# A change to a kernel

A Trainium2 kernel in Tile. Each change is traced through the code before it is run; then its result is given, and at the end why.

## The inputs

The reference program's inputs, by name, type and shape:

~~~text
L0_attn_x: float32 [16, 1024, 256]
L0_attn_ln_gamma: float32 [256]
L0_attn_ln_beta: float32 [256]
L0_attn_Wq: float32 [256, 256]
L0_attn_bq: float32 [256]
L0_attn_Wk: float32 [256, 256]
L0_attn_bk: float32 [256]
L0_attn_Wv: float32 [256, 256]
L0_attn_bv: float32 [256]
L0_attn_Wo: float32 [256, 256]
L0_attn_bo: float32 [256]
L0_ffn_combine_weights: float32 [2048, 8]
L0_ffn_top_idx: int32 [512, 8]
L0_ffn_W1: float32 [8, 256, 1024]
L0_ffn_b1: float32 [8, 1024]
L0_ffn_W2: float32 [8, 1024, 256]
L0_ffn_b2: float32 [8, 256]
L0_c: float32 [16, 256]
L0_wmod: float32 [256, 1536]
~~~

## The kernel

This version passes the check below. Parts that the changes do not touch are left out, as marked.

~~~python
from contextlib import ExitStack
import numpy as np
import concourse.bass as bass
import concourse.tile as tile
from concourse import mybir
from concourse.bass import ts
from concourse.masks import make_identity
from concourse._compat import with_exitstack
F32 = mybir.dt.float32
BF16 = mybir.dt.bfloat16
F32R = mybir.dt.float32r
I32 = mybir.dt.int32
# ... lines 13 to 15 left out
P = 128
EPS = 1e-5
# ... lines 18 to 20 left out
@with_exitstack
def adaln_block_kernel(
    ctx: ExitStack,
    tc: tile.TileContext,
    x: bass.AP,
    ln_gamma: bass.AP,
    ln_beta: bass.AP,
    Wq: bass.AP,
    bq: bass.AP,
    Wk: bass.AP,
    bk: bass.AP,
    Wv: bass.AP,
    bv: bass.AP,
    Wo: bass.AP,
    bo: bass.AP,
    combine: bass.AP,
    top_idx: bass.AP,
    W1: bass.AP,
    b1: bass.AP,
    W2: bass.AP,
    b2: bass.AP,
    cT: bass.AP,
    wmod: bass.AP,
    rope_cos: bass.AP,
    rope_sin: bass.AP,
    out: bass.AP,
):
    nc = tc.nc
    B, L, D = x.shape
    H = 16
    DH = D // H
    KC = D // P
    NT = L // P
    GH = 4
    NG = H // GH
    W = 32
    QC = 512
    NC = L // QC
    TC = QC // P
    scale = 1.0 / float(np.sqrt(DH))
    const = ctx.enter_context(tc.tile_pool(name="const", bufs=1))
    dram = ctx.enter_context(tc.tile_pool(name="dram", bufs=1, space=bass.MemoryType.DRAM))
    ident = const.tile([P, P], F32, name="ident")
    make_identity(nc, ident)
    eps = const.tile([P, NT], F32, name="eps")
    nc.vector.memset(eps, EPS)
    mhalf = const.tile([P, NT], F32, name="mhalf")
    nc.vector.memset(mhalf, -0.5)
    mod_a = dram.tile([B, 3 * D], F32, name="mod_a")
    mod_b = dram.tile([B, 3 * D], F32, name="mod_b")
    with tc.tile_pool(name="mod", bufs=1) as mp, tc.tile_pool(
        name="mod_ps", bufs=2, space=bass.MemoryType.PSUM
    ) as mps:
        c_sb = mp.tile([P, KC, B], F32, name="c_sb")
        nc.sync.dma_start(out=c_sb, in_=cT.rearrange("(k p) b -> p k b", p=P))
        wm = mp.tile([P, KC, 6 * D], F32, name="wm")
        nc.sync.dma_start(out=wm, in_=wmod.rearrange("(k p) n -> p k n", p=P))
        sg = mp.tile([P, KC, B], F32, name="sg")
        nc.scalar.activation(sg, c_sb, AF.Sigmoid)
        nc.vector.tensor_mul(sg, sg, c_sb)
        mod = mp.tile([B, 6 * D], F32, name="mod")
        for n in range(6 * D // 512):
            ps = mps.tile([B, 512], F32, name="ps")
            for k in range(KC):
                nc.tensor.matmul(
                    ps, lhsT=sg[:, k, :], rhs=wm[:, k, ts(n, 512)], start=(k == 0), stop=(k == KC - 1)
                )
            nc.scalar.copy(mod[:, ts(n, 512)], ps)
        for half, dst in ((0, mod_a), (1, mod_b)):
            o = half * 3 * D
            m3 = mod[:, o : o + 3 * D]
            sc, g = m3[:, D : 2 * D], m3[:, 2 * D : 3 * D]
            nc.vector.tensor_scalar_add(sc, sc, 1.0)
            sign = mp.tile([B, D], F32, name="sign")
            nc.vector.tensor_scalar(sign, g, 0.0, 2.0, ALU.is_ge, ALU.mult)
            nc.vector.tensor_scalar_add(sign, sign, -1.0)
            mag = mp.tile([B, D], F32, name="mag")
            nc.vector.tensor_mul(mag, g, sign)
            nc.vector.tensor_scalar_max(mag, mag, 0.25)
            nc.vector.tensor_mul(g, mag, sign)
# ... lines 101 to 106 stand in the diff
        ps_1 = actx.enter_context(tc.tile_pool(name="ps_1", bufs=1, space=bass.MemoryType.PSUM))
        wqk = wts.tile([P, KC, 2, 2, P], F32, name="wqk")
        bcol = wts.tile([P, 2, 2], F32, name="bcol")
        wv_sb = wts.tile([P, KC, D], F32, name="wv_sb")
        wo_sb = wts.tile([P, KC, D], F32, name="wo_sb")
        for dst, src in ((wv_sb, Wv), (wo_sb, Wo)):
            nc.sync.dma_start(out=dst, in_=src.rearrange("(k p) n -> p k n", p=P))
        bo_bc = wts.tile([P, D], F32, name="bo_bc")
        nc.sync.dma_start(out=bo_bc, in_=bo.partition_broadcast(P))
        bvc = wts.tile([P, KC], F32, name="bvc")
        nc.sync.dma_start(out=bvc, in_=bv.rearrange("(k p) -> p k", p=P))
        gam = wts.tile([P, KC], F32, name="gam")
        nc.sync.dma_start(out=gam, in_=ln_gamma)
        bet = wts.tile([P, KC], F32, name="bet")
        nc.sync.dma_start(out=bet, in_=ln_beta)
        cosT = wts.tile([P, L], F32, name="cosT")
        sinT = wts.tile([P, L], F32, name="sinT")
        with tc.tile_pool(name="tab", bufs=1) as tb:
            for n, (wsrc, bsrc) in enumerate(((Wq, bq), (Wk, bk))):
                raw = tb.tile([P, KC, D], F32, name=f"raw{n}", tag=f"raw{n}")
                nc.sync.dma_start(out=raw, in_=wsrc.rearrange("(k p) n -> p k n", p=P))
                for e in range(2):
                    nc.vector.tensor_copy(wqk[:, :, n, e, :], raw[:, :, e::2])
                nc.sync.dma_start(out=bcol[:, n, :], in_=bsrc.rearrange("(p e) -> p e", e=2))
            for dst, src, nm, o in ((cosT, rope_cos, "cos", 0), (sinT, rope_sin, "sin", 1)):
                tab = tb.tile([P, NT, DH], F32, name=f"tab_{nm}", tag=f"tab_{nm}")
                nc.sync.dma_start(out=tab, in_=src)
                for c in range(NC):
                    wide = tb.tile([P, TC, P], F32, name=f"wide_{nm}_{c}", tag="wide")
                    nc.vector.tensor_copy(
                        wide.rearrange("p t (h d) -> p t h d", d=HD),
                        tab[:, ts(c, TC), None, o::2].to_broadcast([P, TC, H, HD]),
                    )
                    pt = ps_1.tile([P, TC, P], F32, name=f"ptab_{nm}_{c}", tag="misc")
                    for i in range(TC):
                        nc.tensor.transpose(pt[:, i, :], wide[:, i, :], ident)
                    nc.scalar.copy(dst[:, ts(c, QC)], pt.rearrange("p t q -> p (t q)"))
        pbo = ps_1.tile([P, D], F32, name="pbo", tag="misc")
        for k in range(KC):
            nc.tensor.matmul(
                pbo,
                lhsT=bvc[:, k : k + 1].to_broadcast([P, P]),
                rhs=wo_sb[:, k, :],
                start=(k == 0),
                stop=(k == KC - 1),
            )
        nc.vector.tensor_tensor(bo_bc, pbo, bo_bc, ALU.add)
        two = actx.enter_context(tc.tile_pool(name="two", bufs=2))
        wk = actx.enter_context(tc.tile_pool(name="wk", bufs=2))
        identb = wts.tile([P, P], BF16, name="identb")
        nc.vector.tensor_copy(identb, ident)
        cmask = wts.tile([P, P], BF16, name="cmask")
        nc.gpsimd.memset(cmask, 0.0)
        nc.gpsimd.affine_select(
            out=cmask, in_=cmask, compare_op=ALU.is_ge, fill=NEG, base=0, pattern=[[-1, P]], channel_multiplier=1
        )
        v_tiles = []
        for n in range(2):
            t = wts.tile([P, NT, H * VW + W - VW], F32, name=f"v_pad{n}", tag=f"v_pad{n}")
            nc.gpsimd.memset(t, 0.0)
            nc.vector.memset(
                t[:, :, 0 : H * VW].rearrange("p t (h c) -> p t h c", c=VW)[:, :, :, DH : DH + 1], 1.0
            )
            v_tiles.append(t)
        RING = 4
        q_ring, k_ring = (
            [wts.tile([P, L], F32, name=f"{nm}o{n}", tag=f"{nm}o{n}") for n in range(RING)] for nm in "qk"
        )
        ops_d = [dram.tile([2, H, W, L], F32, name=f"ops{n}", tag=f"ops{n}") for n in range(2)]
        with tc.tile_pool(name="cst", bufs=1) as cp:
            zeros = cp.tile([P, L], F32, name="zeros")
            nc.vector.memset(zeros, 0.0)
            ones = cp.tile([H, L], F32, name="ones")
            nc.vector.memset(ones, 1.0)
            for d in ops_d:
                for n in range(2):
                    for r in range(DH, W):
                        one = n == 1 and r == DH
                        nc.sync.dma_start(out=d[n, :, r, :], in_=ones if one else zeros[0:H, :])
        max_d = [dram.tile([NC, GH, QC], F32, name=f"max{n}", tag=f"max{n}") for n in range(2)]
# ... lines 187 to 237 stand in the diff
                s["xnT", half] = wk.tile([P, KC, QC], F32, name=f"xnT_{b}_{half}", tag="xnT")
            pt = ps_1.tile([P, TC, P], F32, name=f"ptx_{b}_{half}_{k}", tag="misc")
            for i in range(TC):
                nc.tensor.transpose(pt[:, i, :], s["h", half][:, i, ts(k, P)], ident)
            nc.scalar.activation(
                s["xnT", half][:, k, :],
                pt.rearrange("p t q -> p (t q)"),
                AF.Identity,
# ... lines 246 to 259 stand in the diff
                    t, ps, bcol[:, n, e : e + 1], tab[:, ts(half, QC)], ALU.add, ALU.mult
                )
                s["rot", e, f] = t
            if e == 0:
                return
            first, second = s["rot", 0, 0], s["rot", 0, 1]
            nc.gpsimd.tensor_tensor(first, first, s["rot", 1, 1], ALU.subtract)
# ... lines 267 to 393 stand in the diff
                w = (c + 1) * QC - q0
                last = (c + 1) * TC - 1
                if j == 0:
                    acc[c] = ps_1.tile([P, QC], F32, name=f"o_{b}_{G}_{c}", tag="acc")
                for g in range(GH):
                    h = G * GH + g
                    nc.tensor.matmul(
                        acc[c][W * g : W * (g + 1), QC - w : QC],
                        lhsT=v[:, j, h * VW : h * VW + W],
                        rhs=ps[c, j][:, g, 0:w],
                        start=(j == 0),
                        stop=(j == last),
# ... lines 406 to 412 stand in the diff
                    pt = ps_1.tile([P, TC, P], F32, name=f"po_{b}_{G}_{c}", tag="misc")
                    for k in range(TC):
                        nc.tensor.transpose(pt[:, k, :], oT[:, ts(k, P)], ident)
# ... lines 416 to 430 stand in the diff
            s = S[b]
            oTs = {}
            def turn(c, k):
                if k == 0:
                    oTs[c] = wk.tile([P, KC, QC], F32, name=f"onT_{b}_{c}", tag="onT", bufs=1)
                pt = ps_1.tile([P, TC, P], F32, name=f"pn_{b}_{c}_{k}", tag="misc")
# ... lines 437 to 540 stand in the diff
    NF = FF // P
    NCT = C // P
    N = combine.shape[0]
    shift = L.bit_length() - 1
    assert L == 1 << shift
    idx_pool = ctx.enter_context(tc.tile_pool(name="idx_pool", bufs=1))
    fw = ctx.enter_context(tc.tile_pool(name="fw", bufs=2))
    fk = ctx.enter_context(tc.tile_pool(name="fk", bufs=2))
    fps = ctx.enter_context(tc.tile_pool(name="fps", bufs=2, space=bass.MemoryType.PSUM))
    idx = idx_pool.tile([P, NCT, E], I32, name="idx")
    nc.sync.dma_start(out=idx, in_=top_idx.rearrange("(t p) e -> p t e", p=P))
    bidx = idx_pool.tile([P, NCT, E], I32, name="bidx")
    nc.vector.tensor_single_scalar(bidx, idx, shift, ALU.arith_shift_right)
    widx = idx_pool.tile([P, NCT, E], I32, name="widx")
    nc.vector.tensor_scalar_min(widx, idx, float(N - 1))
    idxf = idx_pool.tile([P, NCT, E], F32, name="idxf")
    nc.vector.tensor_copy(idxf, idx)
    b1_sb = idx_pool.tile([P, E, NF], F32, name="b1_sb")
    nc.sync.dma_start(out=b1_sb, in_=b1)
    def gather(dst, table, index):
        nc.gpsimd.indirect_dma_start(
            out=dst,
            out_offset=None,
            in_=table,
            in_offset=bass.IndirectOffsetOnAxis(ap=index, axis=0),
        )
    xg = idx_pool.tile([P, E, NCT, D], F32, name="xg")
    for e in range(E):
        for t in range(NCT):
            gather(xg[:, e, t, :], out[:, :], idx[:, t, e : e + 1])
    for e in range(E):
        w1_sb = fw.tile([P, KC, FF], F32, name=f"w1_{e}", tag="w1")
        nc.sync.dma_start(out=w1_sb, in_=W1[e].rearrange("(k p) f -> p k f", p=P))
        w2_sb = fw.tile([P, NF, D], F32, name=f"w2_{e}", tag="w2")
        nc.sync.dma_start(out=w2_sb, in_=W2[e].rearrange("(k p) d -> p k d", p=P))
        b2_bc = fw.tile([P, D], F32, name=f"b2_{e}", tag="b2")
        nc.sync.dma_start(out=b2_bc, in_=b2[e].partition_broadcast(P))
        modg = fw.tile([P, NCT, 3 * D], F32, name=f"modg_{e}", tag="modg")
        cw = fw.tile([P, NCT, E], F32, name=f"cw_{e}", tag="cw")
        for t in range(NCT):
            gather(modg[:, t, :], mod_b[:, :], bidx[:, t, e : e + 1])
            gather(cw[:, t, :], combine[:, :], widx[:, t, e : e + 1])
        xe = xg[:, e, :, :]
        mv = fk.tile([P, NCT, 2], F32, name=f"fmv_{e}", tag="fmv")
        for t in range(NCT):
            st = fk.tile([P, 6], F32, name=f"fst_{e}_{t}", tag="fst")
            nc.vector.bn_stats(st, xe[:, t, :])
            nc.vector.bn_aggr(mv[:, t, :], st)
        rstd = fk.tile([P, NCT], F32, name=f"frstd_{e}", tag="frstd")
        nc.gpsimd.tensor_tensor(rstd, mv[:, :, 1], eps[:, :NCT], ALU.add)
        nc.gpsimd.tensor_tensor(rstd, rstd, mhalf[:, :NCT], ALU.pow)
        hn = fk.tile([P, NCT, D], F32, name=f"hn_{e}", tag="hn")
        for t in range(NCT):
            nc.vector.tensor_scalar(
                hn[:, t, :], xe[:, t, :], mv[:, t, 0:1], rstd[:, t : t + 1], ALU.subtract, ALU.mult
            )
        nc.vector.tensor_tensor(hn, hn, modg[:, :, D : 2 * D], ALU.mult)
        nc.vector.tensor_tensor(hn, hn, modg[:, :, 0:D], ALU.add)
        hT = fk.tile([P, KC, C], F32, name=f"hT_{e}", tag="hT")
        for k in range(KC):
            pt = fps.tile([P, NCT, P], F32, name=f"fpt_{e}_{k}", tag="fpt")
            for t in range(NCT):
                nc.tensor.transpose(pt[:, t, :], hn[:, t, ts(k, P)], ident)
            nc.vector.tensor_copy(hT[:, k, :], pt.rearrange("p t q -> p (t q)"))
        gT = fk.tile([P, NF, C], F32, name=f"gT_{e}", tag="gT")
        for f in range(NF):
            ph = fps.tile([P, C], F32, name=f"ph_{e}_{f}", tag="ph")
            for k in range(KC):
                nc.tensor.matmul(
                    ph, lhsT=w1_sb[:, k, ts(f, P)], rhs=hT[:, k, :], start=(k == 0), stop=(k == KC - 1)
                )
            nc.scalar.activation(
                gT[:, f, :], ph, AF.Gelu_apprx_tanh, bias=b1_sb[:, e, f : f + 1]
            )
        for t in range(NCT):
            po = fps.tile([P, D], F32, name=f"fo_{e}_{t}", tag="fo")
            for f in range(NF):
                nc.tensor.matmul(
                    po, lhsT=gT[:, f, ts(t, P)], rhs=w2_sb[:, f, :], start=(f == 0), stop=(f == NF - 1)
                )
            y = fk.tile([P, D], F32, name=f"fy_{e}_{t}", tag="fy")
            nc.vector.tensor_tensor(y, po, b2_bc, ALU.add)
            nc.vector.scalar_tensor_tensor(
                y, y, cw[:, t, e : e + 1], modg[:, t, 2 * D : 3 * D], ALU.mult, ALU.mult
            )
            pi = fps.tile([P, P], F32, name=f"pi_{e}_{t}", tag="fpt")
            nc.tensor.transpose(pi, idxf[:, t, e : e + 1].to_broadcast([P, P]), ident)
            same = fk.tile([P, P], F32, name=f"same_{e}_{t}", tag="same")
            nc.vector.tensor_scalar(same, pi, idxf[:, t, e : e + 1], None, ALU.is_equal)
            psum = fps.tile([P, D], F32, name=f"fs_{e}_{t}", tag="fs")
            nc.tensor.matmul(psum, lhsT=same, rhs=y, start=True, stop=True)
            cur = fk.tile([P, D], F32, name=f"cur_{e}_{t}", tag="cur")
            gather(cur, out[:, :], idx[:, t, e : e + 1])
            nc.vector.tensor_tensor(cur, psum, cur, ALU.add)
# ... lines 635 to 640 left out
def rope_tables(L, d):
# ... lines 642 to 644 left out
    a = (np.arange(L, dtype=np.float32)[:, None] * inv[None, :]).astype(np.float64)
    cos = np.repeat(np.cos(a), 2, axis=1)
    sin = np.stack([-np.sin(a), np.sin(a)], axis=-1).reshape(L, d)
    def tiled(t):
        return np.ascontiguousarray(t.astype(np.float32).reshape(L // P, P, d).transpose(1, 0, 2))
    return tiled(cos), tiled(sin)
def laid_out(inputs):
    a = {k: np.asarray(v) for k, v in inputs.items()}
    _, L, D = a["L0_attn_x"].shape
    E, FF = a["L0_ffn_b1"].shape
    cos, sin = rope_tables(L, 16)
# ... lines 656 to 677 left out
def build(arrays):
    import concourse.bacc as bacc
    nc = bacc.Bacc("TRN2", target_bir_lowering=False, num_devices=1)
    args = [
        nc.dram_tensor(n, v.shape, mybir.dt.from_np(v.dtype), kind="ExternalInput").ap()
        for n, v in arrays.items()
    ]
    B, L, D = arrays["in_x_dram"].shape
    args.append(nc.dram_tensor("out_0_dram", (B * L, D), F32, kind="ExternalOutput").ap())
# ... lines 687 to 694 left out
~~~

## The check

Each version is built for the chip and then run in the instruction-level simulator with its race detector on. The run must end, and the outputs must be finite and agree with the reference within bounds. A version can fail by a data race, a semaphore race, a deadlock, NaN or inf, wrong values, a read of memory that it has not written, or a refusal by the build. The simulator fills memory that was never written with NaN and refuses most reads of bytes that still belong to an earlier tile. Tile gives a tile its slot at its first write; tiles of one tag take their slots in the order in which the code first writes them, while other ready work may be reordered; a deadlock over slots is found when the kernel is built.

## Change 1, to the kernel above

~~~diff
--- before.py
+++ after.py
@@ -101,6 +101,14 @@
             nc.sync.dma_start(out=dst[:, :], in_=m3)
     VW = DH + 1
     HD = DH // 2
+    blocks = [(c, j) for c in range(NC) for j in range((c + 1) * TC)]
+    NS = len(blocks)
+    mid = TC
+    MAX_BLOCKS = (
+        [(i, 0) for i in range(TC - 1, -1, -1)]
+        + [(i, 0) for i in range(TC, NT)]
+        + [(i, 1) for i in range(NT - 1, TC - 1, -1)]
+    )
     with ExitStack() as actx:
         wts = actx.enter_context(tc.tile_pool(name="wts", bufs=1))
         ps_s = actx.enter_context(tc.tile_pool(name="ps_s", bufs=3, space=bass.MemoryType.PSUM))
@@ -187,51 +195,66 @@
         S = [dict() for _ in range(B)]
         def load(b):
             s = S[b]
-            s["x"] = two.tile([P, NT, D], F32, name=f"x_{b}", tag="x", bufs=3)
+            s["x"] = two.tile([P, NT, D], F32, name=f"x_{b}", tag="x", bufs=4)
             nc.sync.dma_start(out=s["x"], in_=x[b].rearrange("(t p) d -> p t d", p=P))
-            s["mod"] = two.tile([P, 3, D], F32, name=f"mod_{b}", tag="mod", bufs=3)
+            s["mod"] = two.tile([P, 3, D], F32, name=f"mod_{b}", tag="mod", bufs=4)
             nc.sync.dma_start(
                 out=s["mod"].rearrange("p a d -> p (a d)"),
                 in_=mod_a[b, :].partition_broadcast(P),
             )
-        def stats(src, name):
-            st = wk.tile([P, TC, 6], F32, name=f"st_{name}", tag=f"st_{name}")
-            mv = wk.tile([P, TC, 2], F32, name=f"mv_{name}", tag=f"mv_{name}")
-            for i in range(TC):
-                nc.vector.bn_stats(st[:, i, :], src[:, i, :])
-                nc.vector.bn_aggr(mv[:, i, :], st[:, i, :])
-            r = wk.tile([P, TC], F32, name=f"rstd_{name}", tag=f"rstd_{name}")
-            nc.gpsimd.tensor_tensor(r, mv[:, :, 1], eps[:, :TC], ALU.add)
-            nc.gpsimd.tensor_tensor(r, r, mhalf[:, :TC], ALU.pow)
-            return mv, r
-        def norm(dst, src, mv, rstd):
-            for i in range(TC):
-                nc.vector.tensor_scalar(
-                    dst[:, i, :], src[:, i, :], mv[:, i, 0:1], rstd[:, i : i + 1], ALU.subtract, ALU.mult
-                )
         def steps_h(b, half):
             s = S[b]
-            bc = [P, TC, D]
             mine = {}
-            def one():
-                mine["x"] = stats(s["x"][:, ts(half, TC), :], "x")
-            def two_():
-                h = wk.tile([P, TC, D], F32, name=f"h_{b}_{half}", tag="h")
-                s["h", half] = h
-                norm(h, s["x"][:, ts(half, TC), :], *mine["x"])
-                nc.gpsimd.tensor_tensor(h, h, s["mod"][:, 1:2, :].to_broadcast(bc), ALU.mult)
-                nc.gpsimd.tensor_tensor(h, h, s["mod"][:, 0:1, :].to_broadcast(bc), ALU.add)
-            def three():
+            def stat(of, i):
+                if i == 0:
+                    mine["st"] = wk.tile([P, TC, 6], F32, name=f"st_{of}_{b}_{half}", tag="st")
+                src = s["x"][:, half * TC + i, :] if of == "x" else s["h", half][:, i, :]
+                nc.vector.bn_stats(mine["st"][:, i, :], src)
+            def whole(of):
+                mv = wk.tile([P, TC, 2], F32, name=f"mv_{of}_{b}_{half}", tag="mv")
+                for i in range(TC):
+                    nc.vector.bn_aggr(mv[:, i, :], mine["st"][:, i, :])
+                mine["r"] = wk.tile([P, TC], F32, name=f"rstd_{of}_{b}_{half}", tag="rstd")
+                nc.vector.tensor_scalar(mine["r"], mv[:, :, 1], EPS, -0.5, ALU.add, ALU.pow)
+                mine["n"] = wk.tile([P, TC], F32, name=f"nmr_{of}_{b}_{half}", tag="nmr")
+                nc.vector.scalar_tensor_tensor(mine["n"], mv[:, :, 0], -1.0, mine["r"], ALU.mult, ALU.mult)
+            def norm(of, u):
+                if of == "x" and u == 0:
+                    s["h", half] = wk.tile([P, TC, D], F32, name=f"h_{b}_{half}", tag="h")
                 h = s["h", half]
-                mine["h"] = stats(h, "h")
-                xh = s["x"][:, ts(half, TC), :]
-                r = wk.tile([P, TC, D], F32, name=f"r_{b}_{half}", tag="r", bufs=1)
-                nc.gpsimd.tensor_tensor(r, h, bo_bc[:, None, :].to_broadcast(bc), ALU.add)
-                nc.gpsimd.tensor_tensor(r, r, s["mod"][:, 2:3, :].to_broadcast(bc), ALU.mult)
-                nc.gpsimd.tensor_tensor(xh, xh, r, ALU.add)
-            def four():
-                norm(s["h", half], s["h", half], *mine["h"])
-            return [one, two_, three, four]
+                for i in (2 * u, 2 * u + 1):
+                    nc.scalar.activation(
+                        h[:, i, :],
+                        s["x"][:, half * TC + i, :] if of == "x" else h[:, i, :],
+                        AF.Identity,
+                        bias=mine["n"][:, i : i + 1],
+                        scale=mine["r"][:, i : i + 1],
+                    )
+            def row(n):
+                return (bo_bc[:, None, :] if n is None else s["mod"][:, n : n + 1, :]).to_broadcast([P, 2, D])
+            def turn(u, n, op):
+                h = s["h", half][:, ts(u, 2), :]
+                nc.gpsimd.tensor_tensor(h, h, row(n), op)
+            def rest(u, n, op):
+                if n is None and u == 0:
+                    mine["rest"] = wk.tile([P, TC, D], F32, name=f"r_{b}_{half}", tag="r", bufs=1)
+                r = mine["rest"][:, ts(u, 2), :]
+                nc.gpsimd.tensor_tensor(r, s["h", half][:, ts(u, 2), :] if n is None else r, row(n), op)
+            def onto(u):
+                xh = s["x"][:, half * TC + 2 * u : half * TC + 2 * u + 2, :]
+                nc.gpsimd.tensor_tensor(xh, xh, mine["rest"][:, ts(u, 2), :], ALU.add)
+            return (
+                [lambda i=i: stat("x", i) for i in range(TC)]
+                + [lambda: whole("x")]
+                + [lambda u=u: norm("x", u) for u in range(2)]
+                + [lambda u=u: turn(u, 1, ALU.mult) for u in range(2)]
+                + [lambda u=u: turn(u, 0, ALU.add) for u in range(2)]
+                + [lambda i=i: stat("h", i) for i in range(TC)]
+                + [lambda: (whole("h"), rest(0, None, ALU.add))]
+                + [lambda: rest(1, None, ALU.add)]
+                + [lambda u=u: (norm("h", u), rest(u, 2, ALU.mult)) for u in range(2)]
+                + [lambda u=u: onto(u) for u in range(2)]
+            )
         def step_xT(b, half, k):
             s = S[b]
             if k == 0:
@@ -246,14 +269,17 @@
                 bias=bet[:, k : k + 1],
                 scale=gam[:, k : k + 1],
             )
-        def step_qk(b, half, n, e):
+        def step_qk(b, half, n, e, k):
             s = S[b]
             xt = s["xnT", half]
-            ps = ps_1.tile([P, QC], F32, name=f"pqk_{b}_{half}_{n}_{e}", tag="misc")
-            for k in range(KC):
-                nc.tensor.matmul(
-                    ps, lhsT=wqk[:, k, n, e, :], rhs=xt[:, k, :], start=(k == 0), stop=(k == KC - 1)
-                )
+            if k == 0:
+                s["ps"] = ps_1.tile([P, QC], F32, name=f"pqk_{b}_{half}_{n}_{e}", tag="misc")
+            ps = s["ps"]
+            nc.tensor.matmul(
+                ps, lhsT=wqk[:, k, n, e, :], rhs=xt[:, k, :], start=(k == 0), stop=(k == KC - 1)
+            )
+            if k < KC - 1:
+                return
             for f, tab in enumerate((cosT, sinT)):
                 t = wk.tile([P, QC], F32, name=f"rot_{b}_{half}_{n}_{e}_{f}", tag=f"rot{e}{f}")
                 nc.vector.scalar_tensor_tensor(
@@ -267,127 +293,135 @@
             nc.gpsimd.tensor_tensor(second, second, s["rot", 1, 0], ALU.add)
             for o, t in ((0, first), (HD, second)):
                 nc.sync.dma_start(out=ops_d[b % 2][n, :, o : o + HD, ts(half, QC)], in_=t)
-        def step_v(b, half, u):
+        def step_v(b, t):
             s = S[b]
-            xt = s["xnT", half]
-            pv = ps_1.tile([P, 2, D], F32, name=f"pv_{b}_{half}_{u}", tag="misc")
-            for i in range(2):
-                for k in range(KC):
-                    nc.tensor.matmul(
-                        pv[:, i, :],
-                        lhsT=xt[:, k, ts(2 * u + i, P)],
-                        rhs=wv_sb[:, k, :],
-                        start=(k == 0),
-                        stop=(k == KC - 1),
-                    )
-            t0 = half * TC + 2 * u
+            xt = s["xnT", t // TC]
+            if t % 2 == 0:
+                s["ps"] = ps_1.tile([P, 2, D], F32, name=f"pv_{b}_{t}", tag="misc")
+            pv = s["ps"]
+            for k in range(KC):
+                nc.tensor.matmul(
+                    pv[:, t % 2, :],
+                    lhsT=xt[:, k, ts(t % TC, P)],
+                    rhs=wv_sb[:, k, :],
+                    start=(k == 0),
+                    stop=(k == KC - 1),
+                )
+            if t % 2 == 0:
+                return
             nc.scalar.copy(
-                v_tiles[b % 2][:, t0 : t0 + 2, 0 : H * VW].rearrange("p t (h c) -> p t h c", c=VW)[
+                v_tiles[b % 2][:, t - 1 : t + 1, 0 : H * VW].rearrange("p t (h c) -> p t h c", c=VW)[
                     :, :, :, 0:DH
                 ],
                 pv.rearrange("p t (h d) -> p t h d", d=DH),
             )
         def prepare(b):
-            steps = []
-            for half in range(NC):
-                steps += [lambda half=half, k=k: step_xT(b, half, k) for k in range(KC)]
-                for n in range(2):
-                    steps += [lambda half=half, n=n, e=e: step_qk(b, half, n, e) for e in range(2)]
-            for half in range(NC):
-                steps += [lambda half=half, u=u: step_v(b, half, u) for u in range(TC // 2)]
-            return steps
-        def at(b, G):
+            return (
+                [[lambda half=half, k=k: step_xT(b, half, k) for k in range(KC)] for half in range(NC)],
+                [
+                    [
+                        lambda half=half, n=n, e=e, k=k: step_qk(b, half, n, e, k)
+                        for n in range(2)
+                        for e in range(2)
+                        for k in range(KC)
+                    ]
+                    for half in range(NC)
+                ],
+                [lambda t=t: step_v(b, t) for t in range(NT)],
+            )
+        def slot(b, G):
             return (b * NG + G) % RING
         def operands(b, G):
             src = ops_d[b % 2]
             for n, ring in enumerate((q_ring, k_ring)):
                 nc.sync.dma_start(
-                    out=ring[at(b, G)],
+                    out=ring[slot(b, G)],
                     in_=src[n, G * GH : (G + 1) * GH, :, :].rearrange("h d t -> (h d) t"),
                 )
         def maxima(b, G):
             mt = {}
-            q, k = q_ring[at(b, G)], k_ring[at(b, G)]
+            q, k = q_ring[slot(b, G)], k_ring[slot(b, G)]
             def block(i, c):
                 half = i // TC
                 if half not in mt:
                     mt[half] = wk.tile([P, half + 1, GH, TC], F32, name=f"mt_{b}_{G}_{half}", tag=f"mt{half}")
                 w = min(QC, (i + 1) * P - c * QC)
                 diag = c == half
-                sc = [
-                    ps_s.tile([P, 2, QC], F32, name=f"m_{b}_{G}_{i}_{c}_{pair}", tag="s") for pair in range(2)
-                ]
-                for h in range(GH):
-                    rows = slice(W * h, W * (h + 1))
-                    nc.tensor.matmul(
-                        sc[h // 2][:, h % 2, 0:w],
-                        lhsT=q[rows, ts(i, P)],
-                        rhs=k[rows, c * QC : c * QC + w],
-                        start=True,
-                        stop=not diag,
-                    )
-                if diag:
-                    for h in range(GH):
+                def products(pair):
+                    sc = ps_s.tile([P, 2, QC], F32, name=f"m_{b}_{G}_{i}_{c}_{pair}", tag="s")
+                    for hh in range(2):
+                        rows = slice(W * (2 * pair + hh), W * (2 * pair + hh + 1))
                         nc.tensor.matmul(
-                            sc[h // 2][:, h % 2, w - P : w], lhsT=identb, rhs=cmask, start=False, stop=True
+                            sc[:, hh, 0:w],
+                            lhsT=q[rows, ts(i, P)],
+                            rhs=k[rows, c * QC : c * QC + w],
+                            start=True,
+                            stop=not diag,
                         )
-                for pair in range(2):
+                    return sc
+                def rest(pair, sc):
+                    if diag:
+                        for hh in range(2):
+                            nc.tensor.matmul(
+                                sc[:, hh, w - P : w], lhsT=identb, rhs=cmask, start=False, stop=True
+                            )
                     nc.vector.tensor_reduce(
                         mt[half][:, c, 2 * pair : 2 * pair + 2, i % TC],
-                        sc[pair][:, :, 0:w],
+                        sc[:, :, 0:w],
                         AX.X,
                         ALU.max,
                         negate=True,
                     )
+                return products, rest
+            def both():
+                t = mt[1]
+                nc.vector.tensor_tensor(t[:, 0], t[:, 0], t[:, 1], ALU.min)
             def place(half):
-                t = mt[half]
-                if half:
-                    nc.vector.tensor_tensor(t[:, 0], t[:, 0], t[:, 1], ALU.min)
                 n = GH * TC
                 pt = ps_1.tile([n, P], F32, name=f"pm_{b}_{G}_{half}", tag="misc")
-                nc.tensor.transpose(pt, t[:, 0].rearrange("p h t -> p (h t)"), ident)
+                nc.tensor.transpose(pt, mt[half][:, 0].rearrange("p h t -> p (h t)"), ident)
                 mr = wk.tile([n, P], F32, name=f"mr_{b}_{G}_{half}", tag="mr")
                 nc.scalar.copy(mr, pt)
                 d = max_d[G % 2]
                 nc.sync.dma_start(out=d[half].rearrange("h (t p) -> (h t) p", p=P), in_=mr)
                 nc.sync.dma_start(out=q[DH::W, ts(half, QC)], in_=d[half])
-            units = [lambda i=i, c=c: block(i, c) for i in range(NT) for c in range(i // TC + 1)]
-            return units, place
+            units = [block(*u) for u in MAX_BLOCKS]
+            return units, both, place
         def attend(b, G):
             s = S[b]
             acc, ps = {}, {}
-            q, k = q_ring[at(b, G)], k_ring[at(b, G)]
+            q, k = q_ring[slot(b, G)], k_ring[slot(b, G)]
             def scores(c, j):
                 q0 = max(c * QC, j * P)
                 w = (c + 1) * QC - q0
-                sc = [
-                    ps_s.tile([P, 2, QC], F32, name=f"s_{b}_{G}_{c}_{j}_{pair}", tag="s") for pair in range(2)
-                ]
-                for h in range(GH):
-                    rows = slice(W * h, W * (h + 1))
-                    nc.tensor.matmul(
-                        sc[h // 2][:, h % 2, 0:w],
-                        lhsT=k[rows, ts(j, P)],
-                        rhs=q[rows, q0 : q0 + w],
-                        start=True,
-                        stop=True,
-                    )
-                p = wk.tile([P, GH, QC], F32, name=f"p_{b}_{G}_{c}_{j}", tag="p", bufs=3)
-                for pair in range(2):
-                    nc.scalar.activation(
-                        p[:, 2 * pair : 2 * pair + 2, 0:w], sc[pair][:, :, 0:w], AF.Exp, scale=scale
-                    )
-                if j * P >= c * QC:
-                    nc.gpsimd.affine_select(
-                        out=p[:, :, 0:P],
-                        in_=p[:, :, 0:P],
-                        compare_op=ALU.is_ge,
-                        fill=0.0,
-                        base=0,
-                        pattern=[[0, GH], [1, P]],
-                        channel_multiplier=-1,
-                    )
-                ps[c, j] = p
+                def products(pair):
+                    sc = ps_s.tile([P, 2, QC], F32, name=f"s_{b}_{G}_{c}_{j}_{pair}", tag="s")
+                    for hh in range(2):
+                        rows = slice(W * (2 * pair + hh), W * (2 * pair + hh + 1))
+                        nc.tensor.matmul(
+                            sc[:, hh, 0:w],
+                            lhsT=k[rows, ts(j, P)],
+                            rhs=q[rows, q0 : q0 + w],
+                            start=True,
+                            stop=True,
+                        )
+                    return sc
+                def rest(pair, sc):
+                    if pair == 0:
+                        ps[c, j] = wk.tile([P, GH, QC], F32, name=f"p_{b}_{G}_{c}_{j}", tag="p", bufs=3)
+                    p = ps[c, j]
+                    nc.scalar.activation(p[:, 2 * pair : 2 * pair + 2, 0:w], sc[:, :, 0:w], AF.Exp, scale=scale)
+                    if pair == 1 and j * P >= c * QC:
+                        nc.gpsimd.affine_select(
+                            out=p[:, :, 0:P],
+                            in_=p[:, :, 0:P],
+                            compare_op=ALU.is_ge,
+                            fill=0.0,
+                            base=0,
+                            pattern=[[0, GH], [1, P]],
+                            channel_multiplier=-1,
+                        )
+                return products, rest
             def values(c, j):
                 v = v_tiles[b % 2]
                 q0 = max(c * QC, j * P)
@@ -406,7 +440,7 @@
                     )
             def finish(c):
                 if G == 0:
-                    s["o", c] = wk.tile([P, TC, D], F32, name=f"o_{b}_{c}", tag=f"o{c}", bufs=1)
+                    s["o", c] = wk.tile([P, TC, D], F32, name=f"o_{b}_{c}", tag=f"o{c}")
                 oT = wk.tile([P, QC], F32, name=f"oT_{b}_{G}_{c}", tag="oT")
                 nc.scalar.copy(oT, acc[c])
                 def turn():
@@ -416,15 +450,12 @@
                     p4 = pt.rearrange("p t (g c) -> p t g c", c=W)
                     rden = wk.tile([P, TC, GH], F32, name=f"rden_{b}_{G}_{c}", tag="rden")
                     nc.vector.reciprocal(rden, p4[:, :, :, DH])
-                    for k in range(TC):
-                        nc.vector.tensor_tensor(
-                            s["o", c][:, k, G * GH * DH : (G + 1) * GH * DH].rearrange(
-                                "p (g d) -> p g d", d=DH
-                            ),
-                            p4[:, k, :, 0:DH],
-                            rden[:, k, :, None].to_broadcast([P, GH, DH]),
-                            ALU.mult,
-                        )
+                    nc.vector.tensor_tensor(
+                        s["o", c][:, :, G * GH * DH : (G + 1) * GH * DH].rearrange("p t (g d) -> p t g d", d=DH),
+                        p4[:, :, :, 0:DH],
+                        rden[:, :, :, None].to_broadcast([P, TC, GH, DH]),
+                        ALU.mult,
+                    )
                 return turn
             return scores, values, finish
         def project(b):
@@ -437,104 +468,136 @@
                 for i in range(TC):
                     nc.tensor.transpose(pt[:, i, :], s["o", c][:, i, ts(k, P)], ident)
                 nc.scalar.copy(oTs[c][:, k, :], pt.rearrange("p t q -> p (t q)"))
-            def out_(c, u):
-                t0 = c * TC + 2 * u
-                po = ps_1.tile([P, 2, D], F32, name=f"pw_{b}_{t0}", tag="misc")
-                for i in range(2):
-                    for k in range(KC):
-                        nc.tensor.matmul(
-                            po[:, i, :],
-                            lhsT=oTs[c][:, k, ts(2 * u + i, P)],
-                            rhs=wo_sb[:, k, :],
-                            start=(k == 0),
-                            stop=(k == KC - 1),
-                        )
+            def out_(c, t):
+                t0 = c * TC + t
+                if t % 2 == 0:
+                    s["pw"] = ps_1.tile([P, 2, D], F32, name=f"pw_{b}_{t0}", tag="misc")
+                po = s["pw"]
+                for k in range(KC):
+                    nc.tensor.matmul(
+                        po[:, t % 2, :],
+                        lhsT=oTs[c][:, k, ts(t, P)],
+                        rhs=wo_sb[:, k, :],
+                        start=(k == 0),
+                        stop=(k == KC - 1),
+                    )
+                if t % 2 == 0:
+                    return
                 y = wk.tile([P, 2, D], F32, name=f"y_{b}_{t0}", tag="y")
                 nc.vector.tensor_tensor(y, po, s["mod"][:, 2:3, :].to_broadcast([P, 2, D]), ALU.mult)
-                nc.gpsimd.tensor_tensor(y, y, s["x"][:, t0 : t0 + 2, :], ALU.add)
+                nc.gpsimd.tensor_tensor(y, y, s["x"][:, t0 - 1 : t0 + 1, :], ALU.add)
                 nc.sync.dma_start(
-                    out=out[b * L + t0 * P : b * L + (t0 + 2) * P, :].rearrange("(t p) d -> p t d", p=P),
+                    out=out[b * L + (t0 - 1) * P : b * L + (t0 + 1) * P, :].rearrange("(t p) d -> p t d", p=P),
                     in_=y,
                 )
             return [
-                [lambda c=c, k=k: turn(c, k) for k in range(KC)]
-                + [lambda c=c, u=u: out_(c, u) for u in range(TC // 2)]
+                ([lambda c=c, k=k: turn(c, k) for k in range(KC)], [lambda c=c, t=t: out_(c, t) for t in range(TC)])
                 for c in range(NC)
             ]
-        blocks = [(c, j) for c in range(NC) for j in range((c + 1) * TC)]
-        NS = len(blocks)
-        mid = TC
         extra = [[] for _ in range((B + 1) * NG * NS)]
         def spread(items, first, last):
             for n, item in enumerate(items):
                 extra[first + n * (last - first) // len(items)].append(item)
+        pairs = [G * NS + n for G in range(NG) for n in (2, mid + 2, mid + 4, mid + 6)]
+        def doubles(items, first):
+            for n, item in enumerate(items):
+                extra[first[n // 2] + n % 2].append(item)
         order = actx.enter_context(tc.manual_schedule(engines=ORDERED))
         load(0)
-        first_h = steps_h(0, 0) + steps_h(0, 1)
-        for item in first_h + prepare(0):
+        for item in steps_h(0, 0) + steps_h(0, 1):
+            item()
+        turns, turned, vs = prepare(0)
+        for half in range(NC):
+            for item in turns[half] + turned[half]:
+                item()
+        for item in vs:
             item()
         load(1)
+        load(2)
         operands(0, 0)
         operands(0, 1)
-        units, place = maxima(0, 0)
-        for n, unit in enumerate(units):
-            unit()
+        units, both, place = maxima(0, 0)
+        hs = steps_h(1, 0) + steps_h(1, 1)
+        for n, (products, rest) in enumerate(units):
+            tiles = [products(pair) for pair in range(2)]
+            for pair in range(2):
+                rest(pair, tiles[pair])
             if n == TC:
                 place(0)
+            for item in hs[n * len(hs) // NS : (n + 1) * len(hs) // NS]:
+                item()
+        both()
         place(1)
         for b in range(B):
             at0 = b * NG * NS
+            at = lambda n, items: extra[at0 + n].extend(items)
             if b + 1 < B:
-                if b == 0:
-                    spread(steps_h(1, 0) + steps_h(1, 1), at0, at0 + 8)
-                spread(prepare(b + 1), at0 + 8 if b == 0 else at0 + 1, at0 + 31)
-                if b + 2 < B:
-                    extra[at0 + 30].append(lambda b=b: load(b + 2))
-                    spread(steps_h(b + 2, 0) + steps_h(b + 2, 1), at0 + 32, at0 + 48)
+                turns, turned, vs = prepare(b + 1)
+                at(0, turns[0])
+                at(mid, turns[1])
+                doubles(turned[0] + turned[1], [at0 + n for n in pairs[:8]])
+                doubles(vs, [at0 + n for n in pairs[12:]])
+            if b > 0:
+                first = 2 * NS if b + 1 < B else 0
+                for c in range(NC):
+                    pn, pw = project(b - 1)[c]
+                    at(first + c * mid, pn)
+                    doubles(pw, [at0 + n for n in pairs if n > first][2 * c : 2 * c + 2])
+            if b + 1 == B:
+                pn, pw = project(b)[0]
+                for n, item in enumerate(pn):
+                    at(NG * NS - 6 + n, [item])
+                doubles(pw, [at0 + n for n in pairs[14:]])
+            if b + 2 < B:
+                spread(steps_h(b + 2, 0) + steps_h(b + 2, 1), at0 + mid + 2, at0 + NG * NS)
+            if b + 3 < B:
+                at(NG * NS - 10, [lambda b=b: load(b + 3)])
             for G in range(NG):
                 nb, nG = (b, G + 2) if G + 2 < NG else (b + 1, G + 2 - NG)
                 if nb < B:
-                    extra[at0 + G * NS + 9].append(lambda nb=nb, nG=nG: operands(nb, nG))
-            spread(project(b)[0], at0 + (NG - 1) * NS + mid + 3, at0 + NG * NS - 1)
-            spread(project(b)[1], at0 + NG * NS + 3, at0 + NG * NS + 8)
-        later = None
+                    at(G * NS + 4, [lambda nb=nb, nG=nG: operands(nb, nG)])
+        behind = None
         for b in range(B):
             for G in range(NG):
                 nb, nG = (b, G + 1) if G + 1 < NG else (b + 1, 0)
-                units, place = maxima(nb, nG) if nb < B else ([], None)
+                units, both, place = maxima(nb, nG) if nb < B else ([], None, None)
                 scores, values, finish = attend(b, G)
                 for n, (c, j) in enumerate(blocks):
-                    scores(c, j)
-                    if n == 0:
-                        if later:
-                            later[0]()
-                            turn = later[1]()
-                    else:
+                    products, rest = scores(c, j)
+                    m_products, m_rest = units[n] if units else (None, None)
+                    def burst(pair):
+                        sc = products(pair)
+                        mx = m_products(1 - pair) if units else None
+                        rest(pair, sc)
+                        if units:
+                            m_rest(1 - pair, mx)
+                    burst(0)
+                    if not units:
+                        burst(1)
+                    if n == 0 and behind:
+                        if behind[2]:
+                            behind[2](1)
+                        behind[0](*blocks[-1])
+                        turn = behind[1](1)
+                    elif n > 0:
+                        if n == mid and place:
+                            place(0)
                         values(*blocks[n - 1])
                         if n == mid:
                             turn = finish(0)
                     if units:
-                        units[n]()
-                    if n == 1:
-                        if b or G:
-                            turn()
-                    elif n == mid + 1:
+                        burst(1)
+                    if n == mid + 1 or n == 1 and behind:
                         turn()
-                    elif place and n == mid:
-                        place(0)
                     for item in extra[(b * NG + G) * NS + n]:
                         item()
-                    if n == 0 and later and later[2]:
-                        later[2]()
-                later = (
-                    lambda values=values: values(*blocks[-1]),
-                    lambda finish=finish: finish(1),
-                    (lambda place=place: place(1)) if place else None,
-                )
-        later[0]()
-        later[1]()()
-        for n in range(NS):
-            for item in extra[B * NG * NS + n]:
+                    if n == NS - 1 and both:
+                        both()
+                behind = values, finish, place
+        behind[0](*blocks[-1])
+        behind[1](1)()
+        for items in project(B - 1)[1]:
+            for item in items:
                 item()
     C, E = top_idx.shape
     FF = W1.shape[2]
~~~

### Trace

1. Hunks in order.
 - Hunk 1 moves `blocks`, `NS` and `mid` up and adds `MAX_BLOCKS`.
 - Hunk 2 gives tags `x` and `mod` four slots. It rewrites `steps_h` into small units on tags `st`, `mv`, `rstd`, `nmr`, `h` and `r`.
 - Hunk 3 splits `step_qk` by `k`; its PSUM tile, tag `misc`, is held in `s["ps"]` across calls.
 - Hunk 4 splits `step_v` by `t`, reworks `prepare`, and splits the `maxima` and `scores` products per pair on tag `s`.
 - Hunk 5 gives tags `o0` and `o1` two slots and merges the divide into one instruction.
 - Hunk 6 splits `out_` by `t`, with its `misc` tile in `s["pw"]`, returns `(pn, pw)` per `c`, and rebuilds the placement of extras and the main loop.

2. Sizes. The rope table width 16 is DH, so D = 256, KC = 2, HD = 8 and VW = 17. `mt[1]` and `both` imply NC = 2, so L = 1024, NT = 8 and TC = 4. `blocks` has 4 + 8 = 12 entries, so NS = 12 and mid = 4. `MAX_BLOCKS` has 4 + 4 + 4 = 12, which matches `units[n]`.

3. PSUM banks. Tag `s` is [P, 2, 512] F32, 4 KiB or two banks, with three slots: six banks. `ps_1` has tags `misc` and `acc`, one bank each. That makes eight, the limit the Trainium skill's PSUM page gives. `pv` and `pw`, [P, 2, 256] F32, fill exactly one bank.

4. `steps_h` operands. `tensor_scalar(mine["r"], mv[:, :, 1], EPS, -0.5, ALU.add, ALU.pow)` is all SBUF. `norm` on ScalarE takes [P, 1] bias and scale, which gives r·x − mean·r. `stat("h", i)` opens a second `st` tile after `whole("x")` has read the first. `mine["rest"]` is created in `rest(0, None, …)`, before `rest(1, None, …)`. Names resolve.

5. Are scores and maxima deadlocked on tag `s`? In `burst(0)`, `products(0)` and `m_products(1)` hold two of three slots, then both are consumed by `rest` and `m_rest`. `burst(1)` repeats with the other pairs. Each third tile needs a slot whose reader is already earlier in code. This closes.

6. Maxima order. For n = 0 to 3 the units are i = 3..0, c = 0, filling `mt[0]`; `place(0)` runs at n = 4. Units 4 to 11 fill `mt[1]`. `both()` runs after the last extras at n = 11, and `behind[2](1)` places half 1 at the next n = 0, before `behind[0]`. The writers precede the readers.

7. Split `misc` tiles. A tile now stays open between two consecutive blocks, so does another `misc` tile come between? `doubles` puts item n at `first[n // 2] + n % 2`. `pairs` within a G start at 2, 6, 8, 10, so the second halves are at 3, 7, 9, 11. Main-loop uses of `misc` are `place(1)` at 0, `turn` at 1, `place(0)` at 4 and `turn` at 5. None falls inside a pair. `turned` (16 items) takes `pairs[:8]`, `vs` (8 items) takes `pairs[12:]`. The split itself closes.

8. Placement of `project(b - 1)`. The lines are `first = 2 * NS if b + 1 < B else 0`, `at(first + c * mid, pn)` and `doubles(pw, [at0 + n for n in pairs if n > first][2 * c : 2 * c + 2])`. For a middle b, first = 24 and the pairs above it start 26, 30, 32, 34.
 - c = 0: `pn` at 24; `pw` pairs 26 and 30, so `out_(0, 0)` at 26, `out_(0, 1)` at 27, `out_(0, 2)` at 30, `out_(0, 3)` at 31.
 - c = 1: `pn` at 24 + 4 = 28; `pw` at 32, 33, 34, 35.
 For the last b, first = 0: c = 0 has `pn` at 0 and `pw` at 2, 3, 6, 7; c = 1 has `pn` at 4.
 So c = 1's turns are issued between the two output pairs of c = 0.

9. Can c = 1's turns start there? `turn` is unchanged: `oTs[c] = wk.tile([P, KC, QC], F32, name=f"onT_{b}_{c}", tag="onT", bufs=1)`. There is one slot. Its first write for c = 1 is `nc.scalar.copy(oTs[c][:, k, :], …)` with k = 0, at extra 28. The slot still belongs to `onT_{b}_0`, whose readers include `lhsT=oTs[c][:, k, ts(t, P)]` in `out_(0, 2)` and `out_(0, 3)` at 30 and 31.

10. Could those readers run first? `out_(0, 2)` opens `pw` under tag `misc`, one slot, after `pn_{b}_1_0` and `pn_{b}_1_1`, which use the same tag. Tiles of a tag are first written in code order. `pn_{b}_1_0` cannot be released until the ScalarE copy reads it, and that copy waits for the `onT` slot. The `onT` slot waits for `out_(0, 2)`, whose `misc` tile waits behind `pn_{b}_1_0`. This is a closed cycle. It does not depend on the unseen `ORDERED`, since tag order alone closes it.

11. Is it reached? `if b > 0` holds at b = 1 whenever B ≥ 2. `load(1)` and `load(2)` run unconditionally, so B is at least 3. With b = 1 and another block after it, the cycle sits at G = 2; otherwise first = 0 gives the same cycle at G = 0. The version before finished all of c = 0 (`spread(project(b)[0], …)`) before c = 1's first turn, so one slot was enough there.

12. Remaining places. The last block's c = 0 has `pn` at 42 and 43 and `pw` at 44 to 47, with c = 1 after the loop, in serial order. `load(b + 3)` at 38 reuses b − 1's `x` slot after its last reader at 35.
 SBUF: `wts` is about 69.2 kB. `two` is 4·8192 + 4·3072 = 45,056 B. `wk` is about 92 kB, and `const` is under 1 kB. Together this is near 207 kB of 212,992 B, the SBUF page's about 208 KiB. The short-lived `cst` adds 8,192 B early on; whether it overlaps the full `wk` in time is not shown. A space refusal is possible but not established.

13. Ranking. The `onT`/`misc` cycle is certain on every schedule and is found when slots are assigned at build. A refusal for space is the only rival that could be met earlier, and it is uncertain. The forecast is a deadlock at c = 1's first copy into `onT` for b = 1.

Verdict before the run: it deadlocks (chance of passing: 3 in 100).

### Result

The version was refused by the build.

~~~text
ValueError: Not enough space for pool "cst" with 8 kb per partition, max_allocated=0 in MemoryType.SB. There was 5.84375 kb per partition left
  Pool allocated at kernel.py:184
  line 756, in kernel: r = run_bass_kernel_spmd(build(arrays), [arrays], core_ids=[0])
  line 751, in build: adaln_block_kernel(tc, *args)
~~~

## Trying a fix

The message gives pool "cst" a need of 8 kb with 5.84375 kb left: 2.15625 kb short. `zeros` and `ones` take 4 kb each, since `ones` uses 16 partitions but costs its row on all. Both stand beside `wts`, `two` and `wk`. The change sets it off: the fourth slots of `x` and `mod` add 8 and 3 kb, the second ones of `o0` and `o1` 8 kb. Step 12 left this open. Only `zeros[0:H, :]` is read, so rows 32 to 47 of that tile can hold the ones; this keeps every new slot. The `onT`/`misc` cycle of steps 9 and 10 stays hidden behind the refusal. A second `onT` slot costs 4 kb, leaving 1.84375 kb, too little for even the smaller `cst`; issuing the turns of c = 1 after `out_(0, 3)` costs none.

~~~diff
--- before.py
+++ after.py
@@ -185,5 +185,5 @@
             zeros = cp.tile([P, L], F32, name="zeros")
             nc.vector.memset(zeros, 0.0)
-            ones = cp.tile([H, L], F32, name="ones")
+            ones = zeros[W : W + H, :]
             nc.vector.memset(ones, 1.0)
             for d in ops_d:
@@ -542,5 +542,5 @@
                 for c in range(NC):
                     pn, pw = project(b - 1)[c]
-                    at(first + c * mid, pn)
+                    at(first + c * (mid + 3), pn)
                     doubles(pw, [at0 + n for n in pairs if n > first][2 * c : 2 * c + 2])
             if b + 1 == B:
~~~

`cst` falls to 4 kb and fits with 1.84375 kb to spare; its ones start at partition 32, apart from the zeros that are read. The turns of c = 1 move to extra 31, or 7 for the last block, appended after `out_(0, 3)` and before the pairs at 32 or 8, so one `onT` slot serves and no open `misc` tile is crossed. The remaining risk is a further fault in the rewritten order or in left-out lines that the early refusal hid. Chance of passing: 77 in 100.

The patched version was refused by the build.

~~~text
DOES NOT COMPILE: (TensorScalarPtr: I-315)Source Kernel "build:"File "kernel.py",line 218 [INTERNAL_ERROR] [NCC_IXCG864] ISA check failed
 6# 0x0000559C2227959B in bin/walrus_driver
[cut]
~~~

### A second try, on top of the first

The first try's space cause held: the refusal over `cst` is gone, and so far no slot deadlock shows. Another fault, hidden before, now appears: an ISA check fails, NCC_IXCG864, on a TensorScalarPtr, I-315, at line 218; the message is cut after its frames. Counting from the second hunk's new start, 195, line 218 is `nc.vector.tensor_scalar(mine["r"], mv[:, :, 1], EPS, -0.5, ALU.add, ALU.pow)`. Other VectorE `tensor_scalar` calls with two immediates passed in the version before; what this one adds is `ALU.pow`, which that version, at its printed lines, ran only on GpSimd. The change moved it. The two GpSimd `tensor_tensor` lines with `eps` and `mhalf`, still used in the expert part, supply the same value in a form known to build. No other printed line gives VectorE a power.

~~~diff
--- before.py
+++ after.py
@@ -216,5 +216,6 @@
                     nc.vector.bn_aggr(mv[:, i, :], mine["st"][:, i, :])
                 mine["r"] = wk.tile([P, TC], F32, name=f"rstd_{of}_{b}_{half}", tag="rstd")
-                nc.vector.tensor_scalar(mine["r"], mv[:, :, 1], EPS, -0.5, ALU.add, ALU.pow)
+                nc.gpsimd.tensor_tensor(mine["r"], mv[:, :, 1], eps[:, :TC], ALU.add)
+                nc.gpsimd.tensor_tensor(mine["r"], mine["r"], mhalf[:, :TC], ALU.pow)
                 mine["n"] = wk.tile([P, TC], F32, name=f"nmr_{of}_{b}_{half}", tag="nmr")
                 nc.vector.scalar_tensor_tensor(mine["n"], mv[:, :, 0], -1.0, mine["r"], ALU.mult, ALU.mult)
~~~

Line 218 no longer asks VectorE for a power, and both new lines repeat forms that the passing kernel had. No tile is added, so the 1.84375 kb stay free. `nmr` now waits for GpSimd, whose inputs all come earlier in code, so no cycle arises. The remaining risk is another refused instruction, such as the merged divide over three free dimensions, or a race or wrong value that only the simulator shows. Chance of passing: 77 in 100.

The patched version passed the check.

The last run passes: power moved back to GpSimd satisfies the build, and the rewritten order ran clean in the simulator; it was not run on a chip. The patch cures both refusals, giving up VectorE's fused `rstd` and c = 1's earlier turns. Delaying those turns was not tested alone.

## Why change 1 failed

The SBUF page of the Trainium skill leaves about 208 KiB per partition usable, and every pool still open on `actx` counts against it when `cst` is entered. Before the change, fewer slots of `x`, `mod`, `o0` and `o1` left room.

A second rule lay behind it: an engine's instruction has to pass the ISA check, and the VectorE add-and-power form does not. The power had stood on GpSimd.

On a chip. The build refuses this version, so no program exists and nothing reaches a chip.

The trace in hindsight. Step 12 went wrong. It reached "near 207 kB of 212,992 B" and set 8,192 B for `cst` beside it, then declared overlap with `wk` "not shown". It is shown: `wk = actx.enter_context(...)` stands above the `cst` block, and `actx` stays open around it. The refusal followed from the trace's own figures.

Step 13 then ranked the `onT`/`misc` cycle above the space. The space message comes from within the call `adaln_block_kernel(tc, *args)`, while Tile's scheduling comes on leaving the TileContext, so the space refusal was met first. Step 1 also miscounts: the diff has seven hunks, not six; nothing later rests on that count.

Step 4 checked the memory and names of the `ALU.pow` line, but not whether VectorE takes that operation. The first try's run showed that the instruction is refused; its message does not name the power, which is inferred from the patch that passed.

The cycle of steps 9 to 11 agrees with the printed order but was never run, since the build stopped earlier. The patched version avoids it by issuing c = 1's turns after `out_(0, 3)`.

To carry over. When a change adds SBUF bytes, by more `bufs`, new tags or larger tiles, total in bytes every pool still open at each pool entry, each with all its tags, including a short-lived one such as `cst`, before weighing slot deadlocks. A pool entered on an `ExitStack` counts until that stack closes. When a change moves an operation to another engine, check that the engine takes that operation.
